# A change to a kernel

A Trainium2 kernel in raw Bass. Each change is traced through the code before it is run; then its result is given, and at the end why.

## The inputs

From the reference program:

~~~python
kernel_name = 'mk_gnn_preln_d2_gnn_r16_4a58ac'
~~~

The reference program's inputs, by name, type and shape:

~~~text
x: float32 [5000, 64]
src: int32 [165000]
dst: int32 [165000]
edge_attr_64: float32 [165000, 64]
edge_weight: float32 [165000]
L0_gnn_encW: float32 [64, 64]
L0_gnn_encb: float32 [64]
L0_gnn_eencW: float32 [64, 64]
L0_gnn_eencb: float32 [64]
L0_gnn_convW1: float32 [4, 64, 128]
L0_gnn_convb1: float32 [4, 128]
L0_gnn_convLnG: float32 [4, 128]
L0_gnn_convLnB: float32 [4, 128]
L0_gnn_convW2: float32 [4, 128, 64]
L0_gnn_convb2: float32 [4, 64]
L0_gnn_t: float32 [4]
L0_gnn_normG: float32 [4, 64]
L0_gnn_normB: float32 [4, 64]
L0_gnn_linW: float32 [64, 64]
L0_gnn_linb: float32 [64]
~~~

## The kernel

This version passes the check below. Parts that the changes do not touch are left out, as marked.

~~~python
from contextlib import ExitStack
import concourse.bass as bass
from concourse import mybir
F32 = mybir.dt.float32
BF16 = mybir.dt.bfloat16
I32 = mybir.dt.int32
ALU = mybir.AluOpType
ACT = mybir.ActivationFunctionType
AX_X = mybir.AxisListType.X
P = 128
N, D, E, L = 5000, 64, 165000, 4
D2 = 2 * D
NT = N // 125
NPAD = P * NT
K = 12
W = P * K
# ... lines 17 to 21 left out
EPAD = 2 * HALF
# ... lines 23 to 43 left out
ROWS = EPAD // W
ROWS_REAL = E // W
assert B_PARTS * K == B_REAL and NPAD == 5120 and CPART * CTILE == FLAT and ZCOLS * P * NW * L == EPAD * D
class Chain:
    def __init__(self, eng, sem, base=0):
        self.eng, self.sem, self.base, self.n = eng, sem, base, 0
    def __call__(self, ins):
        self.n += 1
        ins.then_inc(self.sem, 1)
        self.eng.wait_ge(self.sem, self.base + self.n)
def gnn(nc, x, src, dst, edge_attr, edge_weight, encW, encb, eencW, eencb, W1, b1, lnG, lnB, W2, b2,
# ... lines 55 to 63 left out
    run_head = dram("run_head", [EPAD + NPAD, D])
    acc = [dram(f"acc{i}", [NPAD + P, D]) for i in range(ACCS)]
    ZROW = EPAD
    with ExitStack() as whole:
        def sb(name, shape, dt=F32, ctx=whole):
            return ctx.enter_context(nc.sbuf_tensor(name, shape, dt))[tuple([slice(None)] * len(shape))]
        def sem(name):
            return whole.enter_context(nc.semaphore(name))
        ident = sb("ident", [P, P])
        node = sb("node", [P, NT])
        ones = sb("ones", [P, P])
        attrW = sb("attrW", [P, P])
        attrB = sb("attrB", [P, 1])
        last_idx = sb("last_idx", [P, NT], I32)
        first_idx = sb("first_idx", [P, NT], I32)
        win_hot = sb("win_hot", [P, LW])
# ... lines 80 to 85 stand in the diff
        lnGs = sb("lnGs", [D2, L])
        lnBs = sb("lnBs", [D2, L])
        ln_eps = sb("ln_eps", [P, 1])
        b2s = sb("b2s", [P, L, D])
        nGs = sb("nGs", [P, L, D])
        nBs = sb("nBs", [P, L, D])
        ts = sb("ts", [P, L])
        linWs = sb("linWs", [D, D])
        linbs = sb("linbs", [P, D])
        stats = sb("stats", [P, 3, NT])
        zeros = sb("zeros", [P, ZCOLS])
        zl = whole.enter_context(nc.psum_tensor("zl", [P, W], F32))[:, :]
        rx = whole.enter_context(nc.psum_tensor("rx", [P, W], F32))[:, :]
        turn = whole.enter_context(nc.psum_tensor("turn", [P, 1024], F32))[:, :]
        ps = [bank[:, i * 512:(i + 1) * 512] for bank, count in ((zl, 3), (rx, 3), (turn, 2)) for i in range(count)]
        with ExitStack() as c:
# ... lines 102 to 123 left out
            before = sb("before", [P, NT], F32, c)
# ... lines 125 to 141 left out
            cleared, pool_made, id_made = sem("cleared"), sem("pool_made"), sem("id_made")
            in_dst, in_par, in_x, in_enc, in_bfirst, in_cpen = (
                sem(f"in_{n}") for n in ("dst", "par", "x", "enc", "bfirst", "cpen"))
            out_tabs, out_dst, out_pen, out_h = (
                sem(f"out_{n}") for n in ("tabs", "dst", "pen", "h"))
            dst_f, pen_f, bcnt_ok, bcnt_ps, tiles_ok, cnt_ok = (
                sem(f"has_{n}") for n in ("dstf", "penf", "bcnt", "bcntps", "tiles", "cnt"))
            hots_ok, tiles_ps, end1_ok, prev_ps, before_ps = (
                sem(f"has_{n}") for n in ("hots", "tilesps", "end1", "prevps", "beforeps"))
            xnT_ps, xnT_sb, enc_ps, enc_sb = (
                sem(f"has_{n}") for n in ("xnTps", "xnTsb", "encps", "encsb"))
            g_cleared, norm_v, norm_a, norm_g = (sem(n) for n in ("g_cleared", "norm_v", "norm_a", "norm_g"))
            RG = 5
            in_rows = [sem(f"in_rows{i}") for i in range(RG)]
            set_step = sem("set_step")
            N_CLEAR = 7
            with nc.Block() as block:
                @block.sync
                def _(sp):
# ... lines 161 to 165 left out
                    sp.dma_start(dflat_i[P - 1:P, 0:FLAT_REAL], dst[real:E].unsqueeze(0)).then_inc(in_dst, 16)
# ... lines 167 to 171 left out
                    sp.dma_start(run_pen[EPAD:EPAD + 16].unsqueeze(0), pen_end[:, :]).then_inc(out_pen, 16)
                    sp.wait_ge(out_pen, 32)
                    sp.dma_start(cpen_b[:, :], run_pen[HALF:HALF + 1].unsqueeze(0)).then_inc(in_cpen, 16)
# ... lines 175 to 186 left out
                def _(g):
# ... lines 188 to 201 left out
                    g.tensor_tensor(xn[:, :, :], h_cur[:, :, :], stats[:, 0, :].unsqueeze(2).broadcast_to(per_node),
# ... lines 203 to 205 left out
                    g.tensor_tensor(xn[:, :, :], xn[:, :, :], stats[:, 2, :].unsqueeze(2).broadcast_to(per_node),
# ... lines 207 to 213 left out
                def _(a):
                    a.wait_ge(cleared, 2)
                    for p0, p1 in ((0, 112), (112, N // NT)):
# ... lines 217 to 223 left out
                    with nc.allow_non_contiguous_dma("columns of parameters, once"):
                        a.dma_start(attrB[0:D, :], eencb.unsqueeze(1)).then_inc(in_par, 16)
                        a.dma_start(attrB[D:D2, :], eencb.unsqueeze(1)).then_inc(in_par, 16)
# ... lines 227 to 229 left out
                    a.dma_start(W1s[D:D + 1, :, :], b1.unsqueeze(0)).then_inc(in_par, 16)
# ... lines 231 to 239 left out
                    a.dma_start(linbs[:, :], linb.partition_broadcast(P)).then_inc(in_par, 16)
# ... lines 241 to 293 left out
                def _(v):
# ... lines 295 to 345 left out
                    def encoded(k):
                        v.wait_ge(enc_ps, k + 1)
                        v.tensor_tensor(h_cur[:, k * CT:(k + 1) * CT, :], ps[6 + k % 2].rearrange("p (t d) -> p t d", d=D),
                                        encbs.unsqueeze(1).broadcast_to([P, CT, D]), ALU.add).then_inc(enc_sb, 1)
# ... lines 350 to 390 left out
        with ExitStack() as c:
# ... lines 392 to 400 left out
            step = sb("step", [P, 1], F32, c)
            den = [sb(f"den{i}", [P, W], F32, c) for i in range(2)]
            num = [sb(f"num{i}", [P, W], F32, c) for i in range(2)]
            st_all = sb("st_all", [P, 2, 2, K, D2], F32, c)
            st = [st_all[:, i, :, :, :] for i in range(2)]
# ... lines 406 to 416 left out
            pdiff = sb("pdiff", [1, 2, D], F32, c)
            pmax = sb("pmax", [1, D], F32, c)
            pair = sb("pair", [1, 2, 2, D], F32, c)
            pnew, pold = pair[:, 0, :, :], pair[:, 1, :, :]
            ptmp = sb("ptmp", [1, 2, D], F32, c)
            pagg = sb("pagg", [1, 2, D], F32, c)
            hrow = sb("hrow", [1, D], F32, c)
            hnew = sb("hnew", [1, D], F32, c)
            dn = st_all.rearrange("p b h k c -> p (b h k) c")[:, 0:NT, :]
            hin = sb("hin", [P, 2, MT, D], F32, c)
            hinT = sb("hinT", [D + 1, MT * P], F32, c)
            y = sb("y", [P, MT, D2], F32, c)
            sqjunk = sb("sqjunk", [P, MT, D2], BF16, c)
            yroot = sb("yroot", [P, 2, MT], F32, c)
            xroot = sb("xroot", [P, 2, MT], F32, c)
            yinv = sb("yinv", [P, MT], F32, c)
# ... lines 433 to 449 stand in the diff
            z_ps, u_ok, l_ok, diff_ok, ex_ok, max_ok, sums_ok, back_ps, back_sb = (
                sem(n) for n in ("z_ps", "u_ok", "l_ok", "diff_ok", "ex_ok", "max_ok", "sums_ok", "back_ps", "back_sb"))
            dve_step, node_step, centre_step, den_ok, tcur_ok, gather_go = (
                sem(n) for n in ("dve_step", "node_step", "centre_step", "den_ok", "tcur_ok", "gather_go"))
            carry_ok, prow_ps, pold_in, pdiff_ok, pexp_ok, pnew_ok, patched = (
                sem(n) for n in ("carry_ok", "prow_ps", "pold_in", "pdiff_ok", "pexp_ok", "pnew_ok", "patched"))
            dn_in = in_rows + [sem(f"dn_in{i}") for i in range(RG, MC)]
            DN0 = [16 * NT // RG] * RG + [0] * (MC - RG)
            hin_ok, hinT_ps, hinT_sb, y_ps, ysum_ok, yroot_ok, y_ok, yT_ps, zT_sb, o_ps = (
                sem(n) for n in ("hin_ok", "hinT_ps", "hinT_sb", "y_ps", "ysum_ok", "yroot_ok", "y_ok", "yT_ps", "zT_sb",
                                 "o_ps"))
            x_ok, xsum_ok, xroot_ok, ha_ok, h_ok, tab_out = (
                sem(n) for n in ("x_ok", "xsum_ok", "xroot_ok", "ha_ok", "h_ok", "tab_out"))
            at_ps, at_sb, heads_zero, load_go = sem("at_ps"), sem("at_sb"), sem("heads_zero"), sem("load_go")
            BU = 2 * NG
            idx_last_in = sem("idx_last_in")
            LAST_LISTS = sum(E - h * HALF - FULLW * W - s * W // 2 > 0 for s in range(LAST) for h in range(2))
# ... lines 467 to 475 left out
            with nc.Block() as block:
                @block.sync
                def _(sp):
                    last = sp.value_load(patch_i[0:1, 0:1], min_val=HALF, max_val=EPAD - 1)
                    split = sp.value_load(patch_i[0:1, 1:2], min_val=0, max_val=N - 1)
# ... lines 481 to 520 left out
                        for h in range(2):
                            begin = h * HALF + FULLW * W + s * W // 2
                            sp.dma_start(sums[begin:begin + W // 2, :].rearrange("(p k) c -> p (k c)", k=K // 2),
                                         st[b][:, h, 0:K // 2, :].rearrange("p k c -> p (k c)")).then_inc(st_out[b], 16)
                    sums_v = sums[0:EPAD, :].rearrange("(h w p k) c -> h w p (k c)", h=2, w=NW, p=P)
                    def store(g, w, b):
                        sp.wait_ge(back_sb, BU * (g + 1) + BS0)
                        for h in range(2):
                            sp.dma_start(sums_v[h, w], st[b][:, h, :, :].rearrange("p k c -> p (k c)")
                                         ).then_inc(st_out[b], 16)
                    head_pieces = run_head[0:EPAD, :].rearrange("(g p i) d -> g p (i d)", g=L * NW, p=P)
                    def clear(g):
                        sp.dma_start(head_pieces[g], zeros[:, :]).then_inc(heads_zero, 16)
                    def store_nodes(k):
                        sp.dma_start(h_tab.rearrange("(p t) d -> p t d", t=NT)[:, k * MT:(k + 1) * MT, :],
                                     h_cur[:, k * MT:(k + 1) * MT, :]).then_inc(tab_out, 16)
# ... lines 537 to 549 stand in the diff
                                load(l * LW + 2 * i + 2 + b, 2 * i + 2 + b, b)
                                store(l * LW + 2 * i + b, 2 * i + b, b)
                                clear(l * NW + 2 * i + b)
                        for b in range(2):
                            load_small(l * LW + FULLW + b, b, b)
                            store(l * LW + FULLW - 2 + b, FULLW - 2 + b, b)
                            clear(l * NW + FULLW - 2 + b)
                        for b in range(2):
                            load_small(l * LW + FULLW + 2 + b, 2 + b, b)
                            store_small(l * LW + FULLW + b, b, b)
                            clear(l * NW + FULLW + b)
                        for b in range(2):
                            store_small(l * LW + FULLW + 2 + b, 2 + b, b)
                        for b in range(2):
                            sp.wait_ge(st_out[b], 32 * PAIRS * (l + 1) + 32)
                        sp.dma_start(pold.rearrange("p a d -> p (a d)"), sums[bass.ds(last, 1), :]).then_inc(pold_in, 16)
# ... lines 566 to 577 left out
                    sp.wait_ge(out_lists, 16 * 5)
# ... lines 579 to 585 left out
                def _(g_):
                    def window(g, i, l, b, gt=GT, small=None):
                        if small is None:
                            g_.wait_ge(idx_in[b], 32 * (l * FULL_PAIRS + i + 1))
                            g_.sem_inc(gather_go, 1)
                        for k in range(NG * gt):
                            if k % gt == 0 and (small is None or k == 0):
                                g_.wait_ge(z_ps, NG * g + (k // gt + 1 if small is None else NG) - NG * 2 + Z0)
                                g_.sem_inc(gather_go, 1)
                            for h in range(1 if k == 0 and small is None else 0, 2):
                                g_.indirect_dma_start(xg[b][:, k if small is None else K // 2 + k, h, :], None, h_tab[:, :], bass.IndirectOffsetOnAxis(
                                    ap=idx[b][:, h, k:k + 1] if small is None else idx_last[:, small, h, k:k + 1],
                                    axis=0)).then_inc(xg_in[b][k // gt], 16)
                    with g_.Fori(0, L) as l:
                        g_.wait_ge(tab_out, 16 * MC * l + 16)
                        g_.sem_inc(gather_go, 1)
                        with g_.Fori(0, FULL_PAIRS) as i:
                            for b in range(2):
                                window(l * LW + 2 * i + b, i, l, b)
                        g_.wait_ge(idx_last_in, 16 * LAST_LISTS)
                        for s in range(LAST):
                            window(l * LW + FULLW + s, FULL_PAIRS + s // 2, l, s % 2, GT // 2, s)
                        for b in range(2):
                            g_.wait_ge(st_out[b], 32 * PAIRS * (l + 1) + 32)
                            g_.sem_inc(gather_go, 1)
                        for t_ in range(NT):
                            g_.indirect_dma_start(dn[:, t_, :], None, sums[:, :], bass.IndirectOffsetOnAxis(
                                ap=last_idx[:, t_:t_ + 1], axis=0)).then_inc(dn_in[t_ // MT], 16)
                @block.tensor
                def _(pe):
                    pe.sem_inc(z_ps, Z0)
                    pe.sem_inc(back_ps, BP0)
                    pe.wait_ge(pads_ok, 5)
                    def source_row(g, m):
                        pe.wait_ge(xsrc_ok, m + 1)
                        pe.wait_ge(sums_ok, g - 1 + S0)
                        pe.matmul(src_bank[:, 0:P], xsrc[:, 0:1].broadcast_to([P, P]), ident[:, :], start=True, stop=True
# ... lines 623 to 657 left out
                    def back(g, b, gt=GT):
                        for r in range(BU):
# ... lines 660 to 665 left out
                            sum_v = (den, num)[s_][b][:, 0:NG * gt * P].rearrange("c (p k) -> c k p", k=NG * gt)
# ... lines 667 to 670 left out
                    with pe.Fori(0, L) as l:
# ... lines 672 to 695 left out
                        for k in range(MC + 1):
# ... lines 697 to 705 left out
                                for j in range(MT):
                                    ins = pe.transpose(ps[3][:, j * P:(j + 1) * P], y[:, j, :], ident[:, :])
                                ins.then_inc(yT_ps, 1)
                            if k < MC:
                                pe.wait_ge(hinT_sb, base + k + 1)
                                for j in range(MT):
                                    ins = pe.matmul(ps[6 + k % 2][:, j * P:(j + 1) * P],
                                                    hinT[:, j * P:(j + 1) * P], W1c[:, :], start=True, stop=True)
                                ins.then_inc(y_ps, 1)
                            if k:
                                pe.wait_ge(zT_sb, base + k)
                                if k > 1:
                                    pe.wait_ge(x_ok, base + k - 1)
                                for j in range(MT):
                                    ins = pe.matmul(ps[2][:, j * D:(j + 1) * D], zT[:, j * P:(j + 1) * P], W2c[:, :],
                                                    start=True, stop=True)
                                ins.then_inc(o_ps, 1)
                @block.scalar
                def _(a):
                    a.wait_ge(pads_ok, 5)
                    whole_rows = ROWS_REAL * W
                    for dest, lst in ((src_i, src), (wgt_n, edge_weight)):
                        for r0, r1 in ((0, 96), (96, ROWS_REAL)):
                            a.dma_start(dest[r0:r1, :], lst[r0 * W:r1 * W].rearrange("(r i) -> r i", i=W)).then_inc(in_lists, 16)
                        a.dma_start(dest[ROWS_REAL:ROWS, 0:E - whole_rows], lst[whole_rows:E].unsqueeze(0)).then_inc(in_lists, 16)
                    a.sem_inc(u_ok, U0)
                    a.sem_inc(at_sb, A0)
                    a.sem_inc(l_ok, L0)
                    a.sem_inc(back_sb, BS0)
                    for b in range(2):
                        a.sem_inc(st_out[b], 32)
                    def features(g, b, gt=GT):
                        for gr in range(NG):
                            a.wait_ge(z_ps, NG * (g - 1) + gr + 1 + Z0)
                            a.wait_ge(at_ps, NG * g + gr + 1)
                            a.activation(at[:, gr, 0:gt * P], ps[6 + (b + gr) % 2][:, 0:gt * P], ACT.Copy).then_inc(at_sb, 1)
                    def logits(g, i, l, b, gt=GT):
                        width = NG * gt * P
                        a.wait_ge(sums_ok, g + 1 - 2 + S0)
# ... lines 745 to 752 left out
                        a.activation(zl[:, 0:width], u[b][:, 0:width], ACT.Identity, bias=tcur[:, 1:2], scale=tcur[:, 0:1]
                                     ).then_inc(l_ok, 1)
                    def empty(g, i, l, b, gt=GT):
                        a.wait_ge(st_out[b], 32 * (l * PAIRS + i) + 32)
                        for r in range(BU):
                            gr, s_ = r % NG, r // NG
                            a.wait_ge(back_ps, BU * g + r + 1 + BP0)
                            a.activation(st[b].rearrange("p h k c -> p k h c")[:, gr * gt:(gr + 1) * gt, :,
                                                                               s_ * D:(s_ + 1) * D],
                                         ps[6 + (b + r) % 2][:, 0:gt * P].rearrange("p (k h c) -> p k h c", k=gt, h=2), ACT.Copy
                                         ).then_inc(back_sb, 1)
                    def exponentials(g, width=W):
                        a.wait_ge(diff_ok, g + 1 + D0)
                        a.activation(step[:, :], step[:, :], ACT.Exp, scale=-1.0)
                        a.activation(rx[:, 0:width], rx[:, 0:width], ACT.Exp, scale=-1.0).then_inc(ex_ok, 1)
                    with a.Fori(0, L) as l:
                        g0 = l * LW
# ... lines 770 to 775 stand in the diff
                            logits(g0 + 2 * i + 1, i, l, 1)
                            empty(g0 + 2 * i, i, l, 0)
                            features(g0 + 2 * i + 2, 0)
                            exponentials(g0 + 2 * i + 1)
                            logits(g0 + 2 * i + 2, i + 1, l, 0)
                            empty(g0 + 2 * i + 1, i, l, 1)
                            features(g0 + 2 * i + 3, 1)
                            exponentials(g0 + 2 * i + 2)
                        logits(g0 + FULLW - 1, FULL_PAIRS - 1, l, 1)
                        empty(g0 + FULLW - 2, FULL_PAIRS - 1, l, 0)
                        features(g0 + FULLW, 0, GT // 2)
                        exponentials(g0 + FULLW - 1)
                        for s in range(LAST):
                            logits(g0 + FULLW + s, FULL_PAIRS + s // 2, l, s % 2, GT // 2)
                            empty(g0 + FULLW + s - 1, FULL_PAIRS + (s - 1) // 2, l, (s - 1) % 2, GT // 2 if s else GT)
                            if s < LAST - 1:
                                features(g0 + FULLW + s + 1, (s + 1) % 2, GT // 2)
# ... lines 793 to 830 left out
                def _(v):
# ... lines 832 to 839 left out
                    def hot(g, m):
                        v.wait_ge(src_ps, m + 1)
                        for n, (t0, t1) in enumerate(HALVES):
# ... lines 843 to 847 left out
                            v.tensor_tensor(src_hot[:, t0:t1, :], src_bank[:, 0:P].unsqueeze(1).broadcast_to(shape),
                                            node[:, t0:t1].unsqueeze(2).broadcast_to(shape), ALU.is_equal).then_inc(hot_ok, 1)
                    def window(g, w, i, l, b, width=W, m=None, ahead=False):
# ... lines 851 to 858 left out
                        v.tensor_scalar(step[:, :], segmax[:, 0:1], carry[:, 0:1], 0.0, ALU.subtract, ALU.max)
# ... lines 860 to 864 left out
                        link(v.tensor_scalar(start2[:, :], carry[:, 1:3], step[:, :], None, ALU.mult))
                        v.wait_ge(back_ps, BU * (g - 1) + BP0)
                        v.tensor_tensor_scan(den[b][:, 0:width], keep[b][:, 0:width], rx[:, 0:width], start2[:, 0:1],
                                             ALU.mult, ALU.add).then_inc(den_ok, 1)
                        link(v.scalar_tensor_tensor(out=rx[:, 0:width], in0=u[b][:, 0:width], scalar=EPS, in1=rx[:, 0:width],
                                                    op0=ALU.add, op1=ALU.mult))
                        if ahead:
                            source_of(i + 1, l, b)
                        v.tensor_tensor_scan(num[b][:, 0:width], keep[b][:, 0:width], rx[:, 0:width], start2[:, 1:2],
                                             ALU.mult, ALU.add).then_inc(sums_ok, 1)
                        v.wait_ge(sums_ok, g + 1 + S0)
                        link(v.tensor_copy(carry[:, 1:2], den[b][:, width - 1:width]))
                        link(v.tensor_copy(carry[:, 2:3], num[b][:, width - 1:width]))
                        if ahead:
                            hot(g + 2, m + 2)
                    for b in range(2):
                        v.memset(xg[b][:, 0, 0, :], 0.0).then_inc(pads_ok, 1)
# ... lines 882 to 887 stand in the diff
                    link = Chain(v, centre_step)
                    for n, (mat, parts, width) in enumerate(((W1s, D + 1, D2), (W2s, D2, D), (b2s, P, D))):
                        mean = wmean[0:parts, n, :]
                        link(v.tensor_reduce(mean, mat[:, :, :], AX_X, ALU.add))
                        link(v.tensor_scalar(mean, mean, 1.0 / width, None, ALU.mult))
                        link(v.tensor_tensor(mat[:, :, :], mat[:, :, :], mean.unsqueeze(2).broadcast_to([parts, L, width]),
                                             ALU.subtract))
                    v.memset(hinT[D:D + 1, :], 1.0)
                    def by_edge(t):
                        return t.rearrange("r (p j) -> r p j", j=K)
                    def by_tile(t):
                        return t.rearrange("r (j p) -> r p j", j=K)
                    link = Chain(v, list_step)
                    v.wait_ge(in_lists, 16 * 6)
                    v.tensor_copy(src_n[:, :], src_i[:, :])
                    link(v.tensor_copy(by_edge(src_t), by_tile(src_i)))
                    v.tensor_copy(by_edge(off_t), by_tile(wgt_n))
                    link(v.tensor_scalar(lo_t[:, :], src_t[:, :], 1.0 / NT, 0.5 / NT - 0.5, ALU.mult, ALU.add))
                    link(v.tensor_copy(wgt_n[:, :], off_t[:, :]))
                    link(v.tensor_copy(src_i[:, :], lo_t[:, :]))
                    link(v.tensor_copy(lo_t[:, :], src_i[:, :]))
                    link(v.scalar_tensor_tensor(out=hi_t[:, :], in0=lo_t[:, :], scalar=-float(NT), in1=src_t[:, :],
                                                op0=ALU.mult, op1=ALU.add))
                    for test, bound, shift in ((ALU.is_lt, 0.0, 1.0), (ALU.is_ge, float(NT), -1.0)):
                        link(v.tensor_scalar(off_t[:, :], hi_t[:, :], bound, shift, test, ALU.mult))
                        v.tensor_tensor(lo_t[:, :], lo_t[:, :], off_t[:, :], ALU.subtract)
                        ins = v.scalar_tensor_tensor(out=hi_t[:, :], in0=off_t[:, :], scalar=float(NT), in1=hi_t[:, :],
                                                     op0=ALU.mult, op1=ALU.add)
                        if test == ALU.is_lt:
                            link(ins)
# ... lines 918 to 923 stand in the diff
                        v.memset(carry[:, 1:4], 0.0)
                        v.tensor_copy(W1c[:, :], W1s[:, bass.ds(l, 1), :].rearrange("k l m -> k (l m)"))
                        v.tensor_copy(W2c[:, :], W2s[:, bass.ds(l, 1), :].rearrange("k l m -> k (l m)"))
                        v.wait_ge(ha_ok, MC * l + 1)
                        v.tensor_copy(ncur[:, 0:1, :], nGs[:, bass.ds(l, 1), :])
                        v.tensor_copy(ncur[:, 1:2, :], nBs[:, bass.ds(l, 1), :])
                        v.tensor_copy(lncur[:, 0:1], lnGs[:, bass.ds(l, 1)])
                        v.tensor_copy(lncur[:, 1:2], lnBs[:, bass.ds(l, 1)])
                        v.tensor_tensor(x_acc[:, :, :], x_acc[:, :, :], b2s[:, bass.ds(l, 1), :].broadcast_to([P, NT, D]),
                                        ALU.add)
                        link(v.tensor_copy(tcur[:, 0:1], ts[:, bass.ds(l, 1)]))
                        v.tensor_scalar(tcur[:, 1:2], tcur[:, 0:1], EPS, None, ALU.mult).then_inc(tcur_ok, 1)
                        v.wait_ge(out_lists, 16 * 5)
                        for b in range(2):
                            source_of(0, l, b)
                            hot(l * LW + b, l * FULLW + b)
# ... lines 940 to 958 left out
                        v.tensor_tensor(ptmp[:, :, :], prow[:, 1:3, 0:D], pdiff[:, 0:1, :].broadcast_to(both), ALU.mult)
                        link(v.tensor_tensor(pnew[:, :, :], pold[:, :, :], pdiff[:, 1:2, :].broadcast_to(both), ALU.mult))
# ... lines 961 to 966 left out
                        for k in range(MC + 3):
# ... lines 968 to 980 left out
                            if 0 < k <= MC:
# ... lines 982 to 985 left out
                                v.tensor_tensor(y[:, :, :], ps[6 + (k - 1) % 2].rearrange("p (t d) -> p t d", d=D2),
                                                yinv.unsqueeze(2).broadcast_to([P, MT, D2]), ALU.mult).then_inc(y_ok, 1)
                            if k > 2:
# ... lines 989 to 997 left out
                                v.tensor_tensor(h_cur[:, cs, :], h_cur[:, cs, :],
                                                ncur[:, 1:2, :].broadcast_to([P, MT, D]), ALU.add).then_inc(ha_ok, 1)
                        assert link.n == PER_LAYER, link.n
        with ExitStack() as c:
# ... lines 1002 to 1015 left out
            flat = sb("flat", [P, K, 2], F32, c)
            dup = sb("dup", [P, TW], F32, c)
            move = sb("move", [P, ST], F32, c)
            tgt = [sb(f"tgt{i}", [P, ST], I32, c) for i in range(2)]
            eqw = sb("eqw", [P, NB, TB, P], F32, c)
            tri = sb("tri", [P, P], F32, c)
            djunk = sb("djunk", [P, TB, P], F32, c)
            row_i = sb("row_i", [P, P], I32, c)
            row = sb("row", [P, P], F32, c)
            lo_hot = [sb(f"lo_hot{i}", [P, XT, P], F32, c) for i in range(2)]
            hi_hot = [sb(f"hi_hot{i}", [P, XT, NT], F32, c) for i in range(2)]
            spreadz = [sb(f"spreadz{i}", [P, NT, D], F32, c) for i in range(2)]
            trash_i = sb("trash_i", [P, 1], I32, c)
            trash = sb("trash", [P, 1], F32, c)
            hT = sb("hT", [D, 2, MT * P], F32, c)
            squares = sb("squares", [P, MT, D], BF16, c)
# ... lines 1032 to 1042 stand in the diff
                sem(n) for n in ("heads_out", "hdT_ps", "kept_ok", "scan_ok", "gh_ps", "gh_sb"))
            eq_ok, merged_ps, v_sb, tgt_ok, m_step, scat_go, landed = (
                sem(n) for n in ("eq_ok", "merged_ps", "v_sb", "tgt_ok", "m_step", "scat_go", "landed"))
            z_ok, zsum_ps = sem("z_ok"), sem("zsum_ps")
            tab_in, tab_sum, out_ok = [sem("tab_in0"), sem("tab_in1")], sem("tab_sum"), sem("out_ok")
            MP0, V0, T0, HP0, SC0, GP0, GS0 = NB, NB, 2, 2 * NG, 2 * NG, NG, NG
            Z0, ZS0 = 2 * XT, 2 * XT
            node_sums = [ps[i] for i in range(5)]
            heads_bank, rows_bank, merge_bank = ps[5], (ps[6], ps[7], ps[6]), ps[7]
            WRITES = [len(range(i, ST, ACCS)) for i in range(ACCS)]
            PAIRS = NW // 2
            TP = 4
            PIECES = -(-ST // TP)
            PIECE_END = [min((q + 1) * TB, ST + TP - 1) // TP for q in range(NB)]
            assert XT == PIECES == 5 and NB == 3
            with nc.Block() as block:
                @block.sync
                def _(sp):
                    split = sp.value_load(patch_i[0:1, 1:2], min_val=0, max_val=N - 1)
                    heads = run_head[0:EPAD, :].rearrange("(h w j p) d -> h w p j d", h=2, w=NW, p=P)
                    def load_heads(w, b):
                        sp.wait_ge(hdT_ps, NG * w - NG + HP0)
                        for h in range(2):
                            sp.dma_start(hd[b][:, :, h, :], heads[h, w]).then_inc(hd_in[b], 16)
                    def load_lists(w, b):
                        sp.wait_ge(scan_ok, NG * w - NG + SC0)
                        for h in range(2):
                            sp.dma_start(rp[b][h * D:(h + 1) * D, :], run_pen[bass.ds(h * HALF + w * W, W)]
                                         .partition_broadcast(D)).then_inc(run_in[b], 16)
                        sp.wait_ge(tgt_ok, w + 1)
                        sp.sem_inc(load_go, 1)
                        for h in range(2):
                            piece = bass.ds(h * HALF + w * W, W)
                            for dest, lst in ((sf, src_tile), (wl, wgt_tile), (lol, lo_tile), (hil, hi_tile)):
# ... lines 1077 to 1085 stand in the diff
                    sp.dma_start(h_tab.rearrange("(p t) d -> p (t d)", t=NT),
                                 h_cur.rearrange("p t d -> p (t d)")).then_inc(h2_out, 16)
                    sp.wait_ge(h2_out, 16)
                    with nc.allow_non_contiguous_dma("one row, as a column"):
                        sp.dma_start(hs[1][D:D2, W - 1:W], h_tab[bass.ds(split, 1), :].rearrange("a d -> d a")
                                     ).then_inc(h2_out, 16)
                    sp.wait_ge(heads_out, 16 * NT)
                    load_heads(0, 0)
                    load_heads(1, 1)
                    with sp.Fori(1, PAIRS) as i:
                        for b in range(2):
                            load_heads(2 * i + b, b)
                            load_lists(2 * i + b, b)
                    for i, a in enumerate(acc):
                        sp.wait_ge(added[i], 16 * WRITES[i] * NW)
                        if i >= 2:
                            sp.wait_ge(tab_sum, i - 1)
                        sp.dma_start(tabs[i % 2].rearrange("p t d -> p (t d)"),
                                     a[0:NPAD, :].rearrange("(p t) d -> p (t d)", t=NT)).then_inc(tab_in[i % 2], 16)
                    sp.wait_ge(tab_sum, ACCS)
                    sp.dma_start(out.rearrange("(p t) d -> p (t d)", t=NT),
                                 xin[0:N // NT, :, :].rearrange("p t d -> p (t d)")).then_inc(out_ok, 16)
                    sp.wait_ge(out_ok, 16)
                @block.gpsimd
                def _(g_):
# ... lines 1111 to 1117 stand in the diff
                        if t_ % MT == 0:
                            g_.wait_ge(fh_ok, t_ // MT + 1)
                        g_.indirect_dma_start(run_head[:, :], bass.IndirectOffsetOnAxis(
                            ap=first_idx[:, t_:t_ + 1], axis=0), h_cur[:, t_, :], None).then_inc(heads_out, 16)
                    def scatter(w, b, first=False):
                        g_.wait_ge(tgt_ok, w + 1 + T0)
                        g_.sem_inc(scat_go, 1)
                        for t_ in range(ST):
                            if t_ % TB == 0:
                                g_.wait_ge(v_sb, NB * w + t_ // TB + 1 + V0)
                                g_.sem_inc(scat_go, 1)
                            i, r = t_ % ACCS, t_ // ACCS
                            if not first or r:
                                g_.wait_ge(added[i], 16 * (WRITES[i] * w + r))
                                g_.sem_inc(landed if t_ == ACCS - 1 else scat_go, 1)
                            elif t_ == ACCS - 1:
                                g_.sem_inc(landed, 1)
                            g_.indirect_dma_start(acc[i][:, :], bass.IndirectOffsetOnAxis(
# ... lines 1136 to 1138 left out
                    with g_.Fori(1, PAIRS) as i:
# ... lines 1140 to 1143 left out
                def _(pe):
# ... lines 1145 to 1148 left out
                    for k in range(MC):
                        s_ = k % 2
                        if k > 1:
                            pe.wait_ge(fT_sb, k - 1)
                        for j in range(MT):
                            ins = pe.transpose(ps[s_][0:D, j * P:(j + 1) * P], h_cur[:, k * MT + j, :], ident[:, :])
                        ins.then_inc(fT_ps, 1)
                        pe.wait_ge(fT_sb, k + 1)
                        if k > 1:
                            pe.wait_ge(fo_ok, k - 1)
# ... lines 1159 to 1161 left out
                        ins.then_inc(fo_ps, 1)
                    pe.wait_ge(fo_ok, MC)
# ... lines 1164 to 1224 left out
                def _(a):
                    a.sem_inc(v_sb, V0)
                    a.sem_inc(gh_sb, GS0)
                    for k in range(MC + 1):
                        if k < MC:
                            a.wait_ge(fT_ps, k + 1)
                            if k > 1:
                                a.wait_ge(fo_ps, k - 1)
                            a.activation(hT[:, k % 2, :], ps[k % 2][0:D, :], ACT.Copy).then_inc(fT_sb, 1)
                        if k:
                            a.wait_ge(fc_ok, k)
# ... lines 1236 to 1238 left out
                            ins.then_inc(fsum_ok, 1)
                            a.wait_ge(fsum_ok, k)
                            root = froot[:, (k - 1) % 2, :]
                            a.activation(root, root, ACT.Sqrt, scale=1.0 / D, bias=ln_eps[:, 0:1]).then_inc(froot_ok, 1)
# ... lines 1243 to 1259 left out
                            a.activation(vm[b].rearrange("p t d -> p (t d)")[:, q * 512:q * 512 + cols],
                                         merge_bank[:, 0:cols], ACT.Copy).then_inc(v_sb, 1)
                    masks(0, 0, 0)
                    masks(1, 0, 1)
                    rows(0, 0)
                    with a.Fori(0, PAIRS - 1) as i:
                        for b in range(2):
                            w = 2 * i + b
                            merged(w, b)
                            masks(w + 2, i + 1, b)
                            rows(w + 1, 1 - b)
                    merged(NW - 2, 0)
                    rows(NW - 1, 1)
                    merged(NW - 1, 1)
                @block.vector
                def _(v):
# ... lines 1276 to 1292 stand in the diff
                        if k < MC:
                            cs = slice(k * MT, (k + 1) * MT)
                            v.wait_ge(fo_ps, k + 1)
                            v.tensor_tensor(xin[:, cs, :], xin[:, cs, :],
                                            ps[2 + k % 2][:, 0:MT * D].rearrange("p (t d) -> p t d", d=D), ALU.add
                                            ).then_inc(fo_ok, 1)
                            v.wait_ge(fo_ok, k + 1)
                            link(v.tensor_reduce(fmean[:, :], xin[:, cs, :], AX_X, ALU.add))
                            link(v.tensor_scalar(fmean[:, :], fmean[:, :], 1.0 / D, None, ALU.mult))
                            v.tensor_tensor(h_cur[:, cs, :], xin[:, cs, :], fmean.unsqueeze(2).broadcast_to([P, MT, D]),
                                            ALU.subtract).then_inc(fc_ok, 1)
                        if k:
                            cs = slice((k - 1) * MT, k * MT)
                            v.wait_ge(froot_ok, k)
                            link(v.reciprocal(finv[:, :], froot[:, (k - 1) % 2, :]))
                            link(v.tensor_tensor(h_cur[:, cs, :], h_cur[:, cs, :],
                                                 finv.unsqueeze(2).broadcast_to([P, MT, D]), ALU.mult))
                            v.tensor_scalar(h_cur[:, cs, :], h_cur[:, cs, :], 0.0, None, ALU.max).then_inc(fh_ok, 1)
                    v.wait_ge(ftri, 1)
# ... lines 1312 to 1322 left out
                    def compare(w, i, b, piece, link):
# ... lines 1324 to 1332 left out
                        for n, j, h in tiles:
                            t_ = q * TB + n
                            ins = v.scalar_tensor_tensor(out=djunk[:, n, :], in0=srcB[b][:, h, j * P:(j + 1) * P],
                                                         scalar=sf[b][:, h, j:j + 1], in1=tri[:, :],
                                                         op0=ALU.is_equal, op1=ALU.mult, accum_out=dup[:, t_:t_ + 1])
                        link(ins)
                    def targets(w, b, link):
# ... lines 1340 to 1343 left out
                        link(v.tensor_scalar(move[:, :], srcs, -1.0, trash[:, 0:1], ALU.mult, ALU.add))
# ... lines 1345 to 1356 left out
                    def spread_out(w, b, n):
# ... lines 1358 to 1361 left out
                        v.tensor_tensor(spreadz[(XT * b + n) % 2][:, :, :],
                                        rows_bank[2][:, at_:at_ + D].unsqueeze(1).broadcast_to([P, NT, D]),
                                        hi_hot[b][:, n, :].unsqueeze(2).broadcast_to([P, NT, D]), ALU.mult).then_inc(z_ok, 1)
# ... lines 1365 to 1383 left out
                    v.wait_ge(h2_out, 32)
# ... lines 1385 to 1392 left out
                    v.tensor_tensor(xin[:, 0:24, :], xin[:, 0:24, :], zl.rearrange("p (t d) -> p t d", d=D), ALU.add
                                    )
                    v.tensor_tensor(xin[:, 24:NT, :], xin[:, 24:NT, :],
                                    rx[:, 0:1024].rearrange("p (t d) -> p t d", d=D), ALU.add).then_inc(lin_ok, 1)
                    v.wait_ge(lin_ok, 2)
                    for i in range(ACCS):
                        v.wait_ge(tab_in[i % 2], 16 * (i // 2 + 1))
                        v.tensor_tensor(xin[:, :, :], xin[:, :, :], tabs[i % 2][:, :, :], ALU.add).then_inc(tab_sum, 1)
# ... lines 1401 to 1404 left out
_OUTS = [((N, D), 'float32')]
# ... lines 1406 to 1423 left out
~~~

## The check

Each version is built for the chip and then run in the instruction-level simulator with its race detector on. The run must end, and the outputs must be finite and agree with the reference within bounds. A version can fail by a data race, a semaphore race, a deadlock, NaN or inf, wrong values, a read of memory that it has not written, or a refusal by the build. The simulator fills memory that was never written with NaN and refuses most reads of bytes that still belong to an earlier tile.

## Change 1, to the kernel above

~~~diff
--- before.py
+++ after.py
@@ -80,6 +80,7 @@
         patch_i = sb("patch_i", [P, 3], I32)
         cpen = sb("cpen", [1, 1])
         x_acc = sb("x_acc", [P, NT, D])
+        xin = sb("xin", [P, NT, D])
         h_cur = sb("h_cur", [P, NT, D])
         W1s = sb("W1s", [D + 1, L, D2])
         W2s = sb("W2s", [D2, L, D])
@@ -433,17 +434,15 @@
             xinv = sb("xinv", [P, MT], F32, c)
             zT = sb("zT", [D2, MT * P], F32, c)
             src_i = sb("src_i", [ROWS, W], I32, c)
-            src_n = sb("src_n", [ROWS, W], F32, c)
-            wgt_n = sb("wgt_n", [ROWS, W], F32, c)
-            hi_t = sb("hi_t", [ROWS, W], F32, c)
+            src_n, wgt_n, hi_t = (st_all.rearrange("p b h k c -> p (b h k c)")[0:ROWS, n * W:(n + 1) * W] for n in range(3))
             src_hot = sb("src_hot", [P, NT, P], F32, c)
             src_t, lo_t, off_t = (src_hot.rearrange("p t e -> p (t e)")[0:ROWS, n * W:(n + 1) * W] for n in range(3))
             xsrc = sb("xsrc", [P, 1], F32, c)
             xsrc_ok, src_ps, hot_ok, x_ps = (sem(n) for n in ("xsrc_ok", "src_ps", "hot_ok", "x_ps"))
             src_bank = ps[4]
             HALVES = ((0, NT // 2), (NT // 2, NT))
-            pads_ok, in_lists, list_step, lists_ok, out_lists = (
-                sem(n) for n in ("pads_ok", "in_lists", "list_step", "lists_ok", "out_lists"))
+            pads_ok, in_lists, list_step, lists_ok, out_lists, fx_in, lin_ok = (
+                sem(n) for n in ("pads_ok", "in_lists", "list_step", "lists_ok", "out_lists", "fx_in", "lin_ok"))
             xg_in = [[sem(f"xg_in{i}_{gr}") for gr in range(NG)] for i in range(2)]
             ea_in, idx_in, rp_in, st_out = (
                 [sem(f"{n}{i}") for i in range(2)] for n in ("ea_in", "idx_in", "rp_in", "st_out"))
@@ -537,13 +536,15 @@
                     sp.sem_inc(tab_out, 16)
                     load(0, 0, 0)
                     load(1, 1, 1)
-                    sp.wait_ge(pads_ok, 3)
+                    sp.wait_ge(pads_ok, 6)
                     load_small_lists()
                     tiled = "(r i) -> r i"
                     sp.wait_ge(lists_ok, 1)
                     for n, (dest, lst) in enumerate(((src_flat, src_n), (src_tile, src_t), (wgt_tile, wgt_n), (lo_tile, lo_t),
                                                      (hi_tile, hi_t))):
                         sp.dma_start(dest.rearrange(tiled, i=W), lst[:, :]).then_inc(out_lists, 16)
+                    sp.dma_start(xin[0:N // NT, :, :].rearrange("p t d -> p (t d)"),
+                                 x.rearrange("(p t) d -> p (t d)", t=NT)).then_inc(fx_in, 16)
                     with sp.Fori(0, L) as l:
                         with sp.Fori(0, FULL_PAIRS - 1) as i:
                             for b in range(2):
@@ -770,6 +771,7 @@
                         a.wait_ge(tcur_ok, l + 1)
                         features(g0, 0)
                         logits(g0, 0, l, 0)
+                        a.wait_ge(out_lists, 16 * 5)
                         features(g0 + 1, 1)
                         exponentials(g0)
                         with a.Fori(0, FULL_PAIRS - 1) as i:
@@ -882,6 +884,7 @@
                     v.sem_inc(x_ps, X0)
                     v.memset(src_i[96:ROWS, :], 0).then_inc(pads_ok, 1)
                     v.memset(idx_last[:, :, :, :], 0).then_inc(pads_ok, 1)
+                    v.memset(xin[96:P, :, :], 0.0).then_inc(pads_ok, 1)
                     v.memset(wgt_n[96:ROWS, :], 0.0).then_inc(pads_ok, 1)
                     v.memset(x_acc[:, :, :], 0.0)
                     v.memset(ln_eps[:, :], LN_EPS)
@@ -918,6 +921,9 @@
                         else:
                             ins.then_inc(lists_ok, 1)
                     PER_LAYER = 9 + MC * 4
+                    v.wait_ge(fx_in, 16)
+                    v.tensor_tensor(xin[:, :, :], xin[:, :, :], linbs.unsqueeze(1).broadcast_to([P, NT, D]), ALU.add
+                                    ).then_inc(lin_ok, 1)
                     with v.Fori(0, L) as l:
                         link = Chain(v, node_step, l * PER_LAYER)
                         v.memset(carry[:, 0:1], -BIG)
@@ -1032,11 +1038,10 @@
             froot = sb("froot", [P, 2, MT], F32, c)
             fmean = sb("fmean", [P, MT], F32, c)
             finv = sb("finv", [P, MT], F32, c)
-            xin = sb("xin", [P, NT, D], F32, c)
             tabs = [x_acc, h_cur]
-            fx_in, fclr, ftri, ftrash, fT_ps, fT_sb, fo_ps, fo_ok, f_step, fh_ok, h2_out = (
-                sem(f"f_{n}") for n in ("xin", "clr", "tri", "trash", "Tps", "Tsb", "ops", "ook", "step", "hok", "h2out"))
-            lin_ok, fc_ok, fsum_ok, froot_ok = (sem(f"f_{n}") for n in ("lin", "centred", "sum", "root"))
+            fclr, ftri, ftrash, fT_ps, fT_sb, fo_ps, fo_ok, f_step, fh_ok, h2_out = (
+                sem(f"f_{n}") for n in ("clr", "tri", "trash", "Tps", "Tsb", "ops", "ook", "step", "hok", "h2out"))
+            fc_ok, fsum_ok, froot_ok = (sem(f"f_{n}") for n in ("centred", "sum", "root"))
             hd_in, ls_in, run_in = ([sem(f"{n}{i}") for i in range(2)] for n in ("hd_in", "ls_in", "run_in"))
             added = [sem(f"added{i}") for i in range(ACCS)]
             heads_out, hdT_ps, kept_ok, scan_ok, gh_ps, gh_sb = (
@@ -1077,9 +1082,6 @@
                                 sp.dma_start(dest[b][:, h, :], lst[piece].rearrange("(p k) -> p k", k=K)).then_inc(ls_in[b], 16)
                             sp.dma_start(srcB[b][:, h, :], src_flat[bass.ds(h * HALF + w * W, W)]
                                          .partition_broadcast(P)).then_inc(ls_in[b], 16)
-                    sp.wait_ge(fclr, 1)
-                    sp.dma_start(xin[0:N // NT, :, :].rearrange("p t d -> p (t d)"),
-                                 x.rearrange("(p t) d -> p (t d)", t=NT)).then_inc(fx_in, 16)
                     for b in range(2):
                         load_lists(b, b)
                     sp.wait_ge(fh_ok, MC)
@@ -1111,7 +1113,7 @@
                     g_.sem_inc(landed, 1)
                     g_.iota(trash_i[:, :], [[1, 1]], TRASH, 1).then_inc(ftrash, 1)
                     g_.iota(row_i[:, :], [[1, P]], 0, 0).then_inc(ftrash, 1)
-                    g_.wait_ge(fclr, 2)
+                    g_.wait_ge(fclr, 1)
                     g_.affine_select(out=tri[:, :], in_=tri[:, :], compare_op=ALU.is_gt, fill=0.0, base=0,
                                      pattern=[[-1, P]], channel_multiplier=1).then_inc(ftri, 1)
                     for t_ in range(NT):
@@ -1276,17 +1278,12 @@
                     v.sem_inc(tgt_ok, T0)
                     v.sem_inc(scan_ok, SC0)
                     v.sem_inc(z_ok, Z0)
-                    v.memset(xin[:, :, :], 0.0).then_inc(fclr, 1)
                     v.memset(tri[:, :], 1.0).then_inc(fclr, 1)
                     link = Chain(v, f_step)
                     link(v.memset(hs[1][0:D, W - 1:W], 0.0))
                     v.wait_ge(ftrash, 2)
                     link(v.tensor_copy(trash[:, :], trash_i[:, :]))
                     link(v.tensor_copy(row[:, :], row_i[:, :]))
-                    v.wait_ge(fx_in, 16)
-                    v.tensor_tensor(xin[:, :, :], xin[:, :, :], linbs.unsqueeze(1).broadcast_to([P, NT, D]), ALU.add
-                                    ).then_inc(lin_ok, 1)
-                    v.wait_ge(lin_ok, 1)
                     for k in range(MC + 1):
                         if k:
                             v.wait_ge(fc_ok, k)
~~~

### Trace

1. The hunks in order.
   - xin [P, NT, D] moves to the outermost scope, 2560 fp32 or 10240 bytes per partition.
   - src_n, wgt_n and hi_t become views of st_all, rows 0:ROWS. The sems fx_in and lin_ok are now made in the second section.
   - The sync engine waits for pads_ok 6 instead of 3, and loads x into xin after the list stores.
   - The scalar engine gets `a.wait_ge(out_lists, 16 * 5)` between logits(g0) and features(g0 + 1).
   - The vector engine gets a memset of xin[96:P] with a pads_ok increment, placed before the memset of wgt_n.
   - The vector engine waits for fx_in and adds linbs before the layer loop.
   - The third section loses xin, fx_in and lin_ok, its x load and its xin memset. The fclr wait on gpsimd drops from 2 to 1, and `v.wait_ge(lin_ok, 1)` goes.

2. Do the views fit? st_all has 2·2·12·128 = 6144 elements per partition, and the three views end at 3·1536 = 4608. st[0] covers 0:3072 and st[1] covers 3072:6144. So src_n (0:1536) and wgt_n (1536:3072) lie in st[0], and hi_t (3072:4608) lies in st[1]. E = 165000 gives ROWS_REAL = 107. The assertions and the memset from row 96 agree with ROWS near 108, under 128. The views slice dim 0 as partitions and take a contiguous run, so they are legal for vector operands and for DMA.

3. Can the window results overwrite the lists before they are stored to DRAM? The printed writer of st is `empty`, on the scalar engine. Its first call in layer 0 follows features(g0 + 1), which now follows the out_lists wait for 80. Five stores of 16 make 80, so all five have landed. The gathers into dn come at the end of the layer, after st_out waits whose stores follow back_sb, hence later still. Both halves of st_all are covered by that one wait.

4. Does the new scalar wait close a cycle? It needs the sync stores, which need lists_ok and pads_ok 6. lists_ok is incremented by the vector engine before its fx_in wait and before the layer loop. in_lists comes from DMAs that the scalar engine issues before its layer loop. Then the vector engine waits for fx_in, whose DMA the sync engine issues right after the stores, with no further wait. tcur_ok follows that, and the scalar engine waits for it first. The chain runs one way. In layers 1 to 3 the out_lists value is already 80. No cycle appears; the body of load_small_lists is left out.

5. xin itself: memset of partitions 96 to 127, then a DMA into 0 to 124 (N // NT = 125). The overlap 96 to 124 is ordered because the sync engine waits for all six pads before it issues. Partitions 125 to 127 keep the zeros. The addition of linbs waits for fx_in 16, and that DMA was issued after the memset completed, so the whole tile is written. linbs was loaded in the first section's block. The memset starts at partition 96 and spans 32.

6. pads_ok must be counted again, since an increment was added in the middle. The vector engine's printed order is now:
   - 1 and 2: `v.memset(xg[b][:, 0, 0, :], 0.0)` for b = 0 and 1
   - 3: `v.memset(src_i[96:ROWS, :], 0)`
   - 4: `v.memset(idx_last[:, :, :, :], 0)`
   - 5: `v.memset(xin[96:P, :, :], 0.0)`
   - 6: `v.memset(wgt_n[96:ROWS, :], 0.0)`

   Before the change wgt_n was the fifth, and the waiters for 5 had the full set. The old sync wait for 3 falls short of idx_last, which was the fourth. Since load_small_lists is left out, that cannot be settled from the printed lines, but the new wait of 6 covers idx_last in any case.

7. Which waits still say 5? The tensor engine's `pe.wait_ge(pads_ok, 5)` and the scalar engine's `a.wait_ge(pads_ok, 5)`; neither is in the diff. For the tensor engine the padded operands printed are the xg tiles, counts 1 and 2, so 5 is enough for those.

8. For the scalar engine, what follows the wait? It is `for dest, lst in ((src_i, src), (wgt_n, edge_weight))` with DMAs into rows 0:96, 96:107 and 107:108 of each.
   - src_i: rows 96:108 were cleared by the third memset, which 5 covers.
   - wgt_n: rows 96:107 and the start of row 107 are written by DMA, and the memset of wgt_n[96:ROWS] over the same bytes is the sixth.

   At value 5 the xin memset has completed and the wgt_n memset has not signalled. It may not have started.

9. Does anything else order that memset with those DMAs? Between the scalar wait and its DMA issues there is only `whole_rows = ROWS_REAL * W`. The three src_i DMAs go first on the same queue, but the scalar engine does not wait for them, and the Trainium skill's page on DMA says that a shared queue does not order completions. The sync wait for 6 binds the sync engine alone. The vector engine waits for in_lists 96 only after the memset, before it reads the lists, so the memset does not wait for the DMAs either. Two writes to wgt_n rows 96 to 107 are thus unordered.

10. What would it do to values? The memset has 1536 elements per partition at one cycle each, about 1.6 µs at 0.96 GHz, and a DMA has about 2 µs of fixed cost. The zeros may well land first, and then the numbers are right. If they land after, edge weights of rows 96 to 107 are zeroed. Either way the race detector has two writes with no edge between them.

11. Could a left-out increment rescue the count? An extra pads_ok increment ahead of the printed ones would make 5 cover fewer pads, not more. One from another engine could be met in place of a pad. Neither orders the sixth memset before the scalar wait.

12. The third section. fclr now has one increment, from the memset of tri, and gpsimd waits for 1, which is the one it needs for affine_select. The sync wait on fclr left with the x load. `v.wait_ge(lin_ok, 1)` guarded the first xin read; the producer is now in an earlier block. The later `v.wait_ge(lin_ok, 2)` still counts one from the second section and one from this one. xin here is no longer cleared, but it was filled in full in step 5.

13. Space: the second section trades three 6144-byte tiles for one of 10240, a net fall. The third is unchanged. The first grows by 10240 and its total cannot be formed from the printed lines.

14. Weighing: aliasing, the out_lists guard, fx_in and fclr all hold. The one fault is the unchanged scalar wait for pads_ok 5, which no longer includes the clearing of wgt_n, now sixth. The missing order exists on every schedule and is met near the start of the second section, before any wrong value could reach the output. The forecast is a data race on wgt_n between the vector memset and the scalar engine's list DMA.

Verdict before the run: it fails with a data race (chance of passing: 7 in 100).

### Result

The version failed with a data race.

~~~text
RaceCondition: Single-core race (core 0)
WRITE(st_all) without proper synchronization with prior op WRITE(st_all) which is DVE instruction #108, but this WRITE is only synchronized with DVE instructions through #107. The current op is SDMA packets on HWDGE queue of Activation (qActDynamicHW) engines 0,1,2,3,4,5,6,7,8,9,10 (#25 on engine 0).
Prior Instruction I-3858 : DVE Memset out=[dt.float32@st_all_set+591360:[[6144, 12], [1, 1536]]] mode=Const constant=0  update:S[pads_ok]++1
Current Instruction I-2975 : ACT DMACopy out=[dt.float32@st_all_set+591360:[[6144, 11], [1, 1536]]] in=[dt.float32@in_edge_weight_dram_set+147456:[[1536, 11], [1, 1536]]] queue=qActDynamicHW mode=Copy oob_is_err=True cce_op=AluOpType.bypass single_packet=False ant_dge_precooked=True  update:S[in_lists]+=16
~~~

## Trying a fix

Steps 6 to 9 found it: offset 591360 is 96·6144 + 1536, `wgt_n` row 96; source offset 147456 is 96·1536. DVE #108 is its sixth-counted memset; the scalar wait of 5 stops at #107. Swapping the last two memsets restores what 5 means for every waiter.

~~~diff
--- before.py
+++ after.py
@@ -885,6 +885,6 @@
                     v.memset(src_i[96:ROWS, :], 0).then_inc(pads_ok, 1)
                     v.memset(idx_last[:, :, :, :], 0).then_inc(pads_ok, 1)
+                    v.memset(wgt_n[96:ROWS, :], 0.0).then_inc(pads_ok, 1)
                     v.memset(xin[96:P, :, :], 0.0).then_inc(pads_ok, 1)
-                    v.memset(wgt_n[96:ROWS, :], 0.0).then_inc(pads_ok, 1)
                     v.memset(x_acc[:, :, :], 0.0)
                     v.memset(ln_eps[:, :], LN_EPS)
~~~

The memset of `wgt_n` is fifth again, so the scalar wait of 5 orders it before the edge-weight DMAs. The `xin` memset is sixth, and the sync engine still waits for 6 before loading `x`. No total or semaphore changes. The remaining risk is a second fault that this early stop hid, in the `st_all` views or in left-out lines; the `out_lists` guard and the `fx_in` chain look sound, so a pass is likely. Chance of passing: 88 in 100.

The patched version failed with a data race.

~~~text
RaceCondition: Single-core race (core 0)
WRITE(st_all) without proper synchronization with prior op READ(zero) that updates out_tabs to 112, but this WRITE only waited on out_tabs >= 0. The prior op is SDMA packets on HWDGE queue of SP (qSPDynamicHW) engines 0,1,2,3,4,5,6,7,8,9,10,11,12,13,14,15 (#19 on engine 0).
Prior Instruction I-82 :  SP DMACopy out=[dt.float32@acc4_set:[[2624, 128], [1, 2624]]] in=[dt.float32@zero_set:[[2624, 128], [1, 2624]]] queue=qSPDynamicHW mode=Copy oob_is_err=True cce_op=AluOpType.bypass single_packet=False ant_dge_precooked=True  update:S[out_tabs]+=16
[cut]
~~~

### A second try, on top of the first

The first fault is gone; another that it hid now shows. The printed part names the prior read, not the writer, which is cut. In I-82 the SP queue reads `zero`, 128·2624 elements, into `acc4`, taking `out_tabs` to 112, or 16·7. `st_all` reuses some of those bytes. Before the change its printed writer was `empty`, after the first windows. The views line for `src_n`, `wgt_n` and `hi_t` brings writes at the section's start, and no printed line of their engines waits for `out_tabs`. The writer is likely the vector engine's copy into `src_n` or write of `hi_t`. One vector wait for 16·`N_CLEAR` before the `wgt_n` memset orders all three views: the scalar DMAs follow through `pads_ok` 5. That 112 is the final count is likely.

~~~diff
--- before.py
+++ after.py
@@ -885,4 +885,5 @@
                     v.memset(src_i[96:ROWS, :], 0).then_inc(pads_ok, 1)
                     v.memset(idx_last[:, :, :, :], 0).then_inc(pads_ok, 1)
+                    v.wait_ge(out_tabs, 16 * N_CLEAR)
                     v.memset(wgt_n[96:ROWS, :], 0.0).then_inc(pads_ok, 1)
                     v.memset(xin[96:P, :, :], 0.0).then_inc(pads_ok, 1)
~~~

At 112 the seven counted transfers have landed, so the reads of `zero` precede every view write, on the vector engine directly and on the scalar queue through the fifth pad. The transfers come from the earlier block and need nothing from this wait, so no cycle appears. Two risks remain: an eighth increment of `out_tabs` in left-out lines, and another earlier tile under `st_all` with a transfer still open. A pass is more likely than not. Chance of passing: 77 in 100.

The patched version passed the check.

The run confirms that both reported races are gone, in the simulator only, since the patched version was not run on a chip. The patch cures them and keeps the views. The second writer is cut from the message and was inferred, and 112 as the final count rests on left-out lines. "its printed writer was `empty`" is incomplete: the gathers into `dn` write `st_all` too. The wait also holds back `src_i`'s loads, which do not write `st_all`, since they follow `pads_ok` 5 too.

## Why change 1 failed

Two writes to the same bytes need an order between them, by the first message. In the passing kernel `wgt_n`'s memset was the fifth increment, so the scalar wait for 5 covered it.

The second fault has its own rule: a write to reused bytes must be ordered after every earlier read of them, a DMA's read in an earlier block included. A DMA's read is known to be over once a wait has seen its completion count. Before the change the lists had tiles of their own, and no printed line wrote `st_all` at the start of the section; what ordered its later writes is not shown.

A run on a chip could give wrong values: the engines are unsynchronized except through semaphores, and a memset landing last would zero edge weights. That outcome is not run.

The trace in hindsight. The forecast was right, and by the real cause of the first stop. Steps 6 to 9 decided it, and the first message confirms the pair and step 9's claim that no edge joins them. Step 8 holds: it lists 107:108 as a DMA of its own, and the 11 rows in the message are its rows 96:107.

Step 14 is wrong to call this "the one fault" and to say that the aliasing holds. Step 3 asked only whether later writes could spoil the lists, not whether an earlier block's DMA was still reading the bytes under `st_all`; the run after the first try showed that nothing ordered such a read before a write of `st_all`.

The `out_lists` guard of steps 3 and 4 was beyond the reach of the first run. The patched version passed with it in place.

To carry over. When an increment is inserted among several on one counted semaphore, list the increments in program order again and check for every waiter, on every engine, which writes its count now covers. When a view makes the first write to a tile earlier, check also which earlier accesses, by an engine or a DMA, may still be using the bytes beneath it.
